# A change to a kernel

A Trainium2 kernel in raw Bass. Each change is traced through the code before it is run; then its result is given, and at the end why.

## The inputs

From the reference program:

~~~python
kernel_name = 'mk_flamingo_gated_d2_seqx_r8_4bec26'
~~~

The reference program's inputs, by name, type and shape:

~~~text
x: float32 [8, 128, 256]
ctx_2048: float32 [8, 128, 256]
g_xattn: float32 [2]
g_ffn: float32 [2]
L0_xattn_time_decay: float32 [256]
L0_xattn_time_first: float32 [256]
L0_ffn_w_gate: float32 [1024, 256]
L0_ffn_w_up: float32 [1024, 256]
L0_ffn_w_down: float32 [256, 1024]
L1_xattn_w: float32 [256]
L1_xattn_u: float32 [256]
L1_ffn_w_gate_up: float32 [1408, 256]
L1_ffn_w_down: float32 [256, 704]
~~~

## The kernel

This version passes the check below. Parts that the changes do not touch are left out, as marked.

~~~python
import numpy as np
import concourse.bass as bass
from concourse import mybir
from contextlib import ExitStack
def flamingo_gated_kernel(nc, x_in, ctx_t, chan, eye, w0, w1_gu, w1_dn, scales, out):
    f32, f16, bf16 = mybir.dt.float32, mybir.dt.float16, mybir.dt.bfloat16
    ALU, ACT, AX = mybir.AluOpType, mybir.ActivationFunctionType, mybir.AxisListType
    B, T, C = x_in.shape
    NCH = C // 128
    TP = T + 1
    W2 = NCH * TP
    HID0 = w0.shape[2] // NCH
    NJ0 = HID0 // 128
    PH = w1_gu.shape[0]
    NJ1 = w1_gu.shape[2]
    HID1 = PH * NJ1
    HALF0, HALF1 = HID0 // 2, HID1 // 2
    ROUND = float(3 * 2 ** 22)
    MAGIC = ROUND + 0x6600
    OFF = -1536.0
    QMAX = 127.0
    LN_EPS = 1e-5
    RMS_EPS = 1e-6
    MIN0 = 1e-5
    MIN1 = 1e-8
    L = B
    ctx = ExitStack()
    with ctx:
        def sb(name, shape, dt=f32):
            return ctx.enter_context(nc.sbuf_tensor(name, shape, dt))
        def pb(name, shape, dt=f32):
            return ctx.enter_context(nc.psum_tensor(name, shape, dt))
        def sem(name):
            return ctx.enter_context(nc.semaphore(name))
        X = sb("X", [128, B, C])
        V = sb("V", [128, B, NCH, TP])
        CH = sb("CH", [128, 12])
        I32 = sb("I32", [128, 128])
        I16 = sb("I16", [128, 128], f16)
# ... lines 40 to 54 left out
        SD = sb("SD", [128, NCH])
        RD = sb("RD", [128, NCH])
# ... lines 57 to 60 left out
        UAB = sb("UAB", [128, 2, 2, NCH])
        AB = sb("AB", [128, 2, 2, 2, NCH])
        DIA = sb("DIA", [128, 2, 2, 2, NCH, 128])
        gate = sb("gate", [128, 4])
        DEC = sb("DEC", [128, 2, 2, NCH, TP])
# ... lines 66 to 69 left out
        wworth = sb("wworth", [128, 6])
        absdump = sb("absdump", [128, HID0])
        ST6 = sb("ST6", [128, 2, 6])
        MV = sb("MV", [128, 2, 2])
        VE = sb("VE", [128, 2, 1])
        RSTD = sb("RSTD", [128, 2, 1])
        K = sb("K", [128, 2, C])
        EG = sb("EG", [128, 2, 2, NCH * TP])
        SC = sb("SC", [128, 2, 2, NCH * TP])
        LN = sb("LN", [128, 2, C])
        R0 = sb("R0", [128, 2, C])
        NR = sb("NR", [128, 2, 2, C])
        Y = sb("Y", [128, 2, C])
        FST6 = sb("FST6", [128, 2, 6])
        FMV = sb("FMV", [128, 2, 2])
        XC = sb("XC", [128, 2, C])
        AX1 = sb("AX1", [128, 2, 1])
        RX1 = sb("RX1", [128, 2, 1])
        QS1 = sb("QS1", [128, 2, 1])
        P1 = sb("P1", [128, 2, 8])
        P2 = sb("P2", [128, 2, 8])
        QX = sb("QX", [128, 2, C])
        XQ = sb("XQ", [128, 2, C], bf16)
        GS = sb("GS", [128, 2, HALF1])
        US = sb("US", [128, 2, HALF1])
        SIL = sb("SIL", [128, 2, HALF0])
        H = sb("H", [128, 2, HID0])
        SQ = sb("SQ", [128, HID0])
        SS = sb("SS", [128, 2, 1])
        AX2 = sb("AX2", [128, 2, 1])
        RX2 = sb("RX2", [128, 2, 1])
        QS2 = sb("QS2", [128, 2, 1])
        HM = sb("HM", [128, 2, HID0])
        HQ = sb("HQ", [128, 2, NJ0, 128], bf16)
        OS = sb("OS", [128, 2, C])
# ... lines 105 to 109 left out
        pT16 = pT[:, :].bitcast(f16)
# ... lines 111 to 134 left out
        s_fbn, s_fmv, s_xc, s_ax1, s_rx1, s_qs1, s_qx, s_xT, s_xq, s_mm, s_gs, s_sil, s_us, s_h = map(sem, (
            "ffn_bn_done", "ffn_meanvar", "x_centred", "x_absmax", "x_recip_absmax", "x_quant_scale", "x_rounded",
            "x_transposed", "x_quantised", "gateup_ready", "gate_scaled", "silu_ready", "up_scaled", "h_ready"))
        s_ax2, s_rx2, s_qs2, s_sq, s_hma, s_hmb, s_hT, s_hq, s_dn, s_os = map(sem, (
            "h_absmax", "h_recip_absmax", "h_quant_scale", "h_sumsq", "h_rounded_act", "h_rounded_pool",
            "h_transposed", "h_quantised", "down_ready", "down_in_units"))
        s_oc = sem("down_scaled")
        s_var, s_rg, s_m1, s_unit, s_usq, s_ms, s_hr, s_rg2, s_m2, s_deq = map(sem, (
            "x_var_eps", "x_rstd_over_guard", "x_magnitude", "x_unit", "x_unit_squared", "h_mean_square", "h_rrms",
            "h_unit_over_guard", "h_magnitude", "down_unit"))
        s_pausev, s_pausep = sem("vector_pauses"), sem("pool_pauses")
        block = ctx.enter_context(nc.Block())
        EDGE = 3
        old, new = [(0, i) for i in range(EDGE)], [(1, i) for i in range(EDGE)]
        INTO_FFN = (old[0], old[1], new[0], old[2], new[1], new[2])
        INTO_WKV = (old[0], new[0], old[1], new[1], old[2], new[2])
        INTO_WKV_VECTOR = (old[0], new[0], new[1], old[1], new[2], old[2])
# ... lines 152 to 164 left out
        def has(m, lag):
            return 0 <= m - lag < L
# ... lines 167 to 193 left out
        def _(pool):
# ... lines 195 to 200 left out
            def wkv(layer):
                def step(s, m):
                    if has(m, 0):
                        p, t = m % 2, s + layer * L
                        done = t + 1
                        pool.wait_ge(s_mv, done)
                        pool.sem_inc(s_pausep, 1)
                        g.tensor_scalar(VE[:, p, :], MV[:, p, 1:2], 1.0, LN_EPS, ALU.mult, ALU.add).then_inc(s_ve, 1)
                        pool.wait_ge(s_ve, done)
                        g.tensor_tensor(RSTD[:, p, :], VE[:, p, :], minus_half[:, :], ALU.pow).then_inc(s_rstd, 1)
                    if has(m, 1):
                        p, t = (m - 1) % 2, s - 1 + layer * L
                        if layer == 0 and m == 1:
                            pool.wait_ge(s_v, 16)
                        if layer == 0 and m == 3:
                            pool.wait_ge(s_vr, 16)
                        v = V[:, s - 1, :, :].rearrange("p c t -> p (c t)")
                        pool.wait_ge(s_exp, t + 1)
                        g.tensor_tensor(EG[:, p, 0, :], EG[:, p, 1, :], v, ALU.mult).then_inc(s_ev, 1)
                    if has(m, 3):
                        p, t = (m - 3) % 2, s - 3 + layer * L
                        pool.wait_ge(s_y, t + 1)
                        g.tensor_tensor(X[:, s - 3, :], X[:, s - 3, :], Y[:, p, :], ALU.add).then_inc(s_xw[layer], 1)
                return step
            def ffn(layer):
                G = MIN0 if layer == 0 else MIN1 * QMAX
                def down_unit(s, m):
                    if has(m, 2):
                        p, t = (m - 2) % 2, s - 2 + layer * L
                        q = P2[:, p, :]
                        rg2 = q[:, 2:3] if layer == 0 else P1[:, p, 6:7]
                        pool.wait_ge(s_ax2, t + 1)
                        if layer == 0:
                            pool.wait_ge(s_rg2, t + 1)
                        else:
                            pool.wait_ge(s_unit, t + 1)
                        pool.sem_inc(s_pausep, 1)
                        g.tensor_scalar(q[:, 3:4], AX2[:, p, :], rg2, 1.0, ALU.mult, ALU.max).then_inc(s_m2, 1)
                        pool.wait_ge(s_m2, t + 1)
                        g.tensor_tensor(q[:, 4:5], q[:, 3:4], wworth[:, 2 + layer:3 + layer], ALU.mult).then_inc(s_deq, 1)
                def step(s, m):
                    if layer == 0 and m == 0:
                        pool.wait_ge(s_wworth, 1)
                    if layer == 1:
                        down_unit(s, m)
                    if has(m, 0):
                        p, t = m % 2, s + layer * L
                        q = P1[:, p, :]
                        mul, add = (1.0 + RMS_EPS, RMS_EPS * LN_EPS) if layer == 0 else (1.0, LN_EPS)
                        pool.wait_ge(s_fmv, t + 1)
                        pool.sem_inc(s_pausep, 1)
                        g.tensor_scalar(q[:, 0:1], FMV[:, p, 1:2], mul * G * G, add * G * G, ALU.mult,
                                        ALU.add).then_inc(s_var, 1)
                        pool.wait_ge(s_var, t + 1)
                        g.tensor_tensor(q[:, 1:2], q[:, 0:1], minus_half[:, :], ALU.pow).then_inc(s_rg, 1)
                    if has(m, 2) and layer == 0:
                        p, t = (m - 2) % 2, s - 2
                        q = P2[:, p, :]
                        pool.wait_ge(s_sq, t + 1)
                        pool.wait_ge(s_usq, t + 1)
                        pool.sem_inc(s_pausep, 1)
                        g.tensor_scalar(q[:, 0:1], SS[:, p, :], P1[:, p, 7:8], RMS_EPS * G * G, ALU.mult,
                                        ALU.add).then_inc(s_ms, 1)
                        pool.wait_ge(s_ms, t + 1)
                        g.tensor_tensor(q[:, 1:2], q[:, 0:1], minus_half[:, :], ALU.pow).then_inc(s_hr, 1)
                        pool.wait_ge(s_hr, t + 1)
                        g.tensor_tensor(q[:, 2:3], q[:, 1:2], P1[:, p, 6:7], ALU.mult).then_inc(s_rg2, 1)
                    if has(m, 2) and layer == 0:
                        p, t = (m - 2) % 2, s - 2
                        pool.wait_ge(s_qs2, t + 1)
                        pool.sem_inc(s_pausep, 1)
                        g.tensor_scalar(HM[:, p, HALF0:HID0], H[:, p, HALF0:HID0], QS2[:, p, :], MAGIC, ALU.mult,
                                        ALU.add).then_inc(s_hmb, 1)
                    if has(m, 1) and layer == 1:
                        p, t = (m - 1) % 2, s - 1 + L
                        for h in range(2):
                            pool.wait_ge(s_sil, 2 * t + h + 1)
                            pool.wait_ge(s_us, 2 * (s - 1) + h + 1)
                            pool.wait_ge(s_hT, t - 1)
                            g.tensor_tensor(H[:, p, h * HALF1:(h + 1) * HALF1], SIL[:, h, 0:HALF1], US[:, h, :],
                                            ALU.mult).then_inc(s_h, 1)
                    if layer == 0:
                        down_unit(s, m)
                    if has(m, 3) and layer == 1:
                        p, t = (m - 3) % 2, s - 3 + L
                        if m == 3:
                            pool.wait_ge(s_sin, 32)
                        pool.wait_ge(s_os, s - 3 + 1)
                        g.tensor_tensor(OS[:, p, :], OS[:, p, :], SDb[:, :], ALU.mult).then_inc(s_oc, 1)
                    if has(m, 0):
                        p, t = m % 2, s + layer * L
                        q = P1[:, p, :]
                        pool.wait_ge(s_ax1, t + 1)
                        pool.wait_ge(s_rg, t + 1)
                        pool.sem_inc(s_pausep, 1)
                        g.tensor_scalar(q[:, 2:3], AX1[:, p, :], q[:, 1:2], 1.0, ALU.mult, ALU.max).then_inc(s_m1, 1)
                        pool.wait_ge(s_m1, t + 1)
                        if layer == 0:
                            g.tensor_tensor(q[:, 5:6], q[:, 2:3], wworth[:, 0:1], ALU.mult)
                            g.tensor_tensor(q[:, 6:7], q[:, 2:3], wworth[:, 1:2], ALU.mult).then_inc(s_unit, 1)
                            pool.wait_ge(s_unit, t + 1)
                            pool.sem_inc(s_pausep, 1)
                            g.tensor_scalar(q[:, 7:8], q[:, 6:7], q[:, 6:7], G * G / HID0, ALU.mult, ALU.mult).then_inc(s_usq, 1)
                        else:
                            g.tensor_tensor(q[:, 5:6], q[:, 2:3], wworth[:, 4:5], ALU.mult)
                            g.tensor_tensor(q[:, 6:7], q[:, 2:3], wworth[:, 5:6], ALU.mult).then_inc(s_unit, 1)
                return step
            def with_weights(step):
                def both(s, m):
                    step(s, m)
                    if m == 0:
                        pool.wait_ge(s_wscale, 1)
                        pool.sem_inc(s_pausep, 1)
                        g.tensor_scalar(W0[:, 2, :], W0[:, 2, :], wscale[:, 2:3], ROUND, ALU.mult,
                                        ALU.add).then_inc(s_wB, 1)
                return both
            def with_d1(step):
                def both(s, m):
                    step(s, m)
                    if m == 2:
                        pool.wait_ge(s_rcp, 2)
                        pool.wait_ge(s_d1, 16)
                        for c in range(NCH):
                            g.tensor_scalar(D1m[:, c, :], D1[:, c, :], RD[:, c:c + 1], MAGIC, ALU.mult,
                                            ALU.add).then_inc(s_d1m, 1)
                return both
            phases(pool, [wkv(0), with_weights(ffn(0)), with_d1(wkv(1)), ffn(1)])
        @block.scalar
        def _(act):
            a = nc.scalar
            act.wait_ge(s_chan, 16)
            a.activation(wexp[:, :], CH[:, 0:2], ACT.Exp).then_inc(s_wexp, 1)
            act.wait_ge(s_wexp, 1)
            a.activation(dec[:, 0, :], wexp[:, :], ACT.Exp, scale=-1.0)
            a.activation(dec[:, 1, :], CH[:, 4:6], ACT.Exp).then_inc(s_d, 1)
            a.activation(gate[:, 0:2], CH[:, 8:10], ACT.Tanh, scale=-1.0)
            a.activation(gate[:, 2:4], CH[:, 10:12], ACT.Tanh).then_inc(s_gate, 1)
            act.wait_ge(s_u, 1)
            a.activation(AB[:, :, 0, :, :], UAB[:, :, :, :], ACT.Exp).then_inc(s_ab, 1)
            def diagonals(layer):
                act.wait_ge(s_gab, 1)
                act.wait_ge(s_eye, 16)
                for kind in range(2):
                    for term in range(2):
                        for c in range(NCH):
                            last = a.activation(DIA[:, layer, kind, term, c, :], I32[:, :], ACT.Copy,
                                                scale=AB[:, layer, kind, term, c:c + 1])
                last.then_inc(s_dia, 1)
            def wkv(layer, weights):
                def step(s, m):
                    if m == layer:
                        a.preload_act_table_set("natural_log_exp_and_others")
                    if layer == 0 and m == 0:
                        diagonals(0)
                    if m == 1:
                        act.wait_ge(s_pads, 1)
                    if has(m, 1):
                        p, t = (m - 1) % 2, s - 1 + layer * L
                        act.wait_ge(s_kT, t + 1)
                        a.activation(EG[:, p, 1, :].rearrange("p (c t) -> p c t", c=NCH)[:, :, 1:TP],
                                     pK[p][:, 0:C].rearrange("p (c t) -> p c t", c=NCH), ACT.Exp).then_inc(s_exp, 1)
                    if layer == 0 and m == 2:
                        diagonals(1)
                    weights(s, m)
                    if has(m, 2):
                        p, t = (m - 2) % 2, s - 2 + layer * L
                        act.wait_ge(s_nd, t + 1)
                        a.activation(LN[:, p, :], pND[p][:, 1, :], ACT.Ln).then_inc(s_ln, 1)
                        act.wait_ge(s_ln, t + 1)
                        a.activation(R0[:, p, :], LN[:, p, :], ACT.Exp, scale=-1.0).then_inc(s_r0, 1)
                return step
            def abs_piece(s, m):
                if 2 <= m < L:
                    matrix_loaded = {2: 0, 4: 1, 5: 2}
                    if m in matrix_loaded:
                        act.wait_ge(s_w0[matrix_loaded[m]], 16)
                    w = W0[:, :, :].rearrange("p m n -> p (m n)")
                    a.activation(absdump[:, :], w[:, bass.ds((s - 2) * HID0, HID0)], ACT.Abs,
                                 accum_out=wabs[:, bass.ds(s - 2, 1)]).then_inc(s_abs, 1)
            def w1_block(s, m):
                if has(m, 2):
                    p = (m - 2) % 2
                    act.wait_ge(s_w1t, s - 1)
                    src = pB[p][:, 0:4 * PH].rearrange("q (a n) -> q a n", a=4)
                    a.activation(W1q[:, :, :, bass.ds(s - 2, 1)].rearrange("q a n j -> q a (n j)"), src, ACT.Copy,
                                 bias=OFF).then_inc(s_w1q, 1)
                if has(m, 0):
                    p = m % 2
                    if m == 0:
                        act.wait_ge(s_rcp, 1)
                        act.wait_ge(s_magic, 1)
                    for h in range(2):
                        last = a.activation(W1m[:, p, h, :], W1[:, h, s, :], ACT.Identity,
                                            scale=R1[:, bass.ds(s + h * NJ1, 1)], bias=magic[0:PH, :])
                    last.then_inc(s_w1m, 1)
                if m == 3:
                    for c in range(NCH):
                        act.wait_ge(s_d1t, c + 1)
                        a.activation(D1q[:, :, c:C:NCH], pD[c][0:PH, :].rearrange("q (j n) -> q j n", j=NJ1),
                                     ACT.Copy, bias=OFF).then_inc(s_d1q, 1)
            def ffn(layer):
                half = HALF0 if layer == 0 else HALF1
                def silu(s, m, h):
                    if has(m, 1):
                        p, t = (m - 1) % 2, s - 1 + layer * L
                        act.wait_ge(s_unit, t + 1)
                        if layer == 0:
                            act.wait_ge(s_mm, 2 * t + h + 1)
                            src = pP[h][:, 0, 0:half]
                        else:
                            act.wait_ge(s_gs, 2 * (s - 1) + h + 1)
                            src = GS[:, h, :]
                        a.activation(SIL[:, h, 0:half], src, ACT.Silu, scale=P1[:, p, 5:6]).then_inc(s_sil, 1)
                def x_evacuate(s, m):
                    if has(m, 1) and layer == 1:
                        p, t = (m - 1) % 2, s - 1 + L
                        act.wait_ge(s_xT, t + 1)
                        a.activation(XQ[:, p, :], pT16[:, 0:C], ACT.Copy, bias=OFF).then_inc(s_xq, 1)
                def down_units(s, m):
                    if has(m, 3) and layer == 1:
                        p, t = (m - 3) % 2, s - 3 + L
                        act.wait_ge(s_deq, t + 1)
                        act.wait_ge(s_dn, t + 1)
                        if m >= L:
                            act.wait_ge(s_xf[1], s - 4)
                        a.activation(OS[:, p, :], pO[:, 0:C], ACT.Copy, scale=P2[:, p, 4:5]).then_inc(s_os, 1)
                def h_round(s, m):
                    if has(m, 2):
                        p, t = (m - 2) % 2, s - 2 + layer * L
                        n = HALF0 if layer == 0 else HID1
                        act.wait_ge(s_qs2, t + 1)
                        a.activation(HM[:, p, 0:n], H[:, p, 0:n], ACT.Copy, scale=QS2[:, p, :], bias=MAGIC).then_inc(s_hma, 1)
                def x_round(s, m):
                    if has(m, 0):
                        p, t = m % 2, s + layer * L
                        act.wait_ge(s_qs1, t + 1)
                        a.activation(QX[:, p, :], XC[:, p, :], ACT.Copy, scale=QS1[:, p, :], bias=MAGIC).then_inc(s_qx, 1)
                def h_evacuate(s, m):
                    if has(m, 2):
                        p, t = (m - 2) % 2, s - 2 + layer * L
                        k = 128 if layer == 0 else PH
                        act.wait_ge(s_hT, t + 1)
                        a.activation(HQ[0:k, p, :, :], pH[0:k, :, :], ACT.Copy, bias=OFF).then_inc(s_hq, 1)
                def h_squares(s, m):
                    if has(m, 1) and layer == 0:
                        p, t = (m - 1) % 2, s - 1
                        act.wait_ge(s_h, 2 * t + 2)
                        a.activation(SQ[:, :], H[:, p, :], ACT.Square, accum_out=SS[:, p, :]).then_inc(s_sq, 1)
                def step(s, m):
                    x_evacuate(s, m)
                    if layer == 1:
                        h_round(s, m)
                    silu(s, m, 0)
                    down_units(s, m)
                    silu(s, m, 1)
                    if layer == 0:
                        h_round(s, m)
                    x_round(s, m)
                    if m == 0:
                        a.preload_act_table_set("silu_and_others")
                    h_evacuate(s, m)
                    h_squares(s, m)
                return step
            def w0_sign(w):
                if w < 2:
                    act.wait_ge(s_wA, w + 1)
                else:
                    act.wait_ge(s_wB, 1)
                a.activation(W0q[:, w, :], W0[:, w, :], ACT.Sign, bias=unround[:, :]).then_inc(s_w0q, 1)
            def with_signs(step, signs):
                def both(s, m):
                    step(s, m)
                    if m in signs:
                        w0_sign(signs[m])
                return both
            phases(act, [with_signs(wkv(0, abs_piece), {L: 0, L + 1: 1}), with_signs(ffn(0), {1: 2}), wkv(1, w1_block),
                         ffn(1)])
        @block.vector
        def _(dve):
# ... lines 480 to 485 left out
            v.tensor_scalar(UAB[:, :, 0, :], u, 0.0, -1.0, ALU.max, ALU.mult)
            v.tensor_scalar(UAB[:, :, 1, :], u, 0.0, None, ALU.min).then_inc(s_u, 1)
            def wkv(layer):
                def step(s, m):
                    if has(m, 1):
                        p, t = (m - 1) % 2, s - 1 + layer * L
                        dve.wait_ge(s_rstd, t + 1)
                        v.tensor_scalar(K[:, p, :], X[:, s - 1, :], MV[:, p, 0:1], RSTD[:, p, :], ALU.subtract,
                                        ALU.mult).then_inc(s_k, 1)
                    if has(m, 0):
                        p, t = m % 2, s + layer * L
                        if layer == 0:
                            if m == 0:
                                dve.wait_ge(s_x0, 16)
                            if m == 2:
                                dve.wait_ge(s_xr, 16)
                        else:
                            dve.wait_ge(s_xf[0], s + 1)
                        v.bn_stats(ST6[:, p, :], X[:, s, :]).then_inc(s_bn, 1)
                    if has(m, 2):
                        p, t = (m - 2) % 2, s - 2 + layer * L
                        dve.wait_ge(s_ev, t + 1)
                        if m == 2:
                            dve.wait_ge(s_dec, layer + 1)
                        v.tensor_tensor_scan(out=SC[:, p, :, :].rearrange("p k n -> p (k n)"),
                                             data0=DEC[:, layer, :, :, :].rearrange("p k c t -> p (k c t)"),
                                             data1=EG[:, p, :, :].rearrange("p k n -> p (k n)"),
                                             initial=0.0, op0=ALU.mult, op1=ALU.add).then_inc(s_scan, 1)
                    if has(m, 0):
                        p, t = m % 2, s + layer * L
                        dve.wait_ge(s_bn, t + 1)
                        dve.sem_inc(s_pausev, 1)
                        v.bn_aggr(MV[:, p, :], ST6[:, p, :]).then_inc(s_mv, 1)
                        if layer == 0 and m == 0:
                            consts()
                    if has(m, 3):
                        p, t = (m - 3) % 2, s - 3 + layer * L
                        dve.wait_ge(s_r0, t + 1)
                        v.tensor_tensor(NR[:, p, :, :], pND[p][:, :, :], R0[:, p, None, :].to_broadcast([128, 2, C]),
                                        ALU.mult).then_inc(s_nr, 1)
                    if has(m, 3):
                        p, t = (m - 3) % 2, s - 3 + layer * L
                        dve.wait_ge(s_nr, t + 1)
                        v.scalar_tensor_tensor(out=Y[:, p, :], in0=NR[:, p, 1, :], scalar=-2.0, in1=NR[:, p, 0, :],
                                               op0=ALU.add, op1=ALU.mult).then_inc(s_y, 1)
                    if layer == 0 and m in (1, 2):
                        multipliers(m - 1)
                return step
            def multipliers(layer):
                for c in range(NCH):
                    last = v.tensor_scalar(DEC[:, layer, :, c, 2:TP],
                                           ones[:, 0:2 * (TP - 2)].rearrange("p (k t) -> p k t", k=2),
                                           dec[:, layer, c:c + 1], None, ALU.mult)
                last.then_inc(s_dec, 1)
            def consts():
                dve.wait_ge(s_gate, 1)
                dve.wait_ge(s_ab, 1)
                for layer in range(2):
                    last = v.tensor_scalar(AB[:, layer, 1, :, :], AB[:, layer, 0, :, :], gate[:, layer:layer + 1],
                                           None, ALU.mult)
                last.then_inc(s_gab, 1)
                dve.wait_ge(s_ones, 1)
                dve.wait_ge(s_cst, 1)
                dve.wait_ge(s_d, 1)
                dve.wait_ge(s_eye, 16)
                v.tensor_copy(I16[:, :], I32[:, :]).then_inc(s_i16, 1)
            def w1_rowmax(h):
                if h == 0:
                    dve.wait_ge(s_w1, 16)
                v.tensor_reduce(S1[:, h * NJ1:(h + 1) * NJ1], W1[:, h, :, :], AX.X, ALU.max,
                                apply_absolute_value=True).then_inc(s_amx, 1)
            def ffn(layer):
                half = HALF0 if layer == 0 else HALF1
                def stats(s, m):
                    if has(m, 0):
                        p, t = m % 2, s + layer * L
                        dve.wait_ge(s_xw[layer], s + 1)
                        v.bn_stats(FST6[:, p, :], X[:, s, :]).then_inc(s_fbn, 1)
                def meanvar(s, m):
                    if has(m, 0):
                        p, t = m % 2, s + layer * L
                        dve.wait_ge(s_fbn, t + 1)
                        dve.sem_inc(s_pausev, 1)
                        v.bn_aggr(FMV[:, p, :], FST6[:, p, :]).then_inc(s_fmv, 1)
                def centre(s, m):
                    if has(m, 0):
                        p, t = m % 2, s + layer * L
                        dve.wait_ge(s_fmv, t + 1)
                        v.tensor_scalar(XC[:, p, :], X[:, s, :], FMV[:, p, 0:1], None, ALU.subtract).then_inc(s_xc, 1)
                def x_absmax(s, m):
                    if has(m, 0):
                        p, t = m % 2, s + layer * L
                        dve.wait_ge(s_xc, t + 1)
                        v.tensor_reduce(AX1[:, p, :], XC[:, p, :], AX.X, ALU.max,
                                        apply_absolute_value=True).then_inc(s_ax1, 1)
                def x_recip(s, m):
                    if has(m, 0):
                        p, t = m % 2, s + layer * L
                        dve.wait_ge(s_ax1, t + 1)
                        v.reciprocal(RX1[:, p, :], AX1[:, p, :]).then_inc(s_rx1, 1)
                def x_scale(s, m):
                    if has(m, 0):
                        p, t = m % 2, s + layer * L
                        dve.wait_ge(s_rg, t + 1)
                        dve.wait_ge(s_rx1, t + 1)
                        v.tensor_scalar(QS1[:, p, :], RX1[:, p, :], P1[:, p, 1:2], QMAX, ALU.min, ALU.mult).then_inc(s_qs1, 1)
                def x_evacuate(s, m):
                    if has(m, 1) and layer == 0:
                        p, t = (m - 1) % 2, s - 1
                        dve.wait_ge(s_xT, t + 1)
                        v.tensor_scalar(XQ[:, p, :], pT16[:, 0:C], OFF, None, ALU.add).then_inc(s_xq, 1)
                def gate_scaled(s, m, h):
                    if has(m, 1):
                        p, t = (m - 1) % 2, s - 1 + L
                        if m == 1 and h == 0:
                            dve.wait_ge(s_sin, 32)
                        dve.wait_ge(s_mm, 2 * t + h + 1)
                        v.tensor_tensor(GS[:, h, :], pP[h][:, 0, 0:half], S1b[:, h, :], ALU.mult).then_inc(s_gs, 1)
                def up_scaled(s, m, h):
                    if has(m, 1):
                        v.tensor_tensor(US[:, h, :], pP[h][:, 1, 0:half], S1b[:, 2 + h, :], ALU.mult).then_inc(s_us, 1)
                def product(s, m, h):
                    if has(m, 1):
                        p, t = (m - 1) % 2, s - 1
                        if m >= 3:
                            dve.wait_ge(s_hT, t - 1)
                        dve.wait_ge(s_mm, 2 * t + h + 1)
                        dve.wait_ge(s_sil, 2 * t + h + 1)
                        v.tensor_tensor(H[:, p, h * half:(h + 1) * half], SIL[:, h, 0:half], pP[h][:, 1, 0:half],
                                        ALU.mult).then_inc(s_h, 1)
                def h_absmax(s, m):
                    if has(m, 2):
                        p, t = (m - 2) % 2, s - 2 + layer * L
                        dve.wait_ge(s_h, 2 * t + 2)
                        v.tensor_reduce(AX2[:, p, :], H[:, p, 0:2 * half], AX.X, ALU.max,
                                        apply_absolute_value=True).then_inc(s_ax2, 1)
                def h_recip(s, m):
                    if has(m, 2):
                        p, t = (m - 2) % 2, s - 2 + layer * L
                        dve.wait_ge(s_ax2, t + 1)
                        v.reciprocal(RX2[:, p, :], AX2[:, p, :]).then_inc(s_rx2, 1)
                def h_scale(s, m):
                    if has(m, 2):
                        p, t = (m - 2) % 2, s - 2 + layer * L
                        dve.wait_ge(s_rg2 if layer == 0 else s_unit, t + 1)
                        dve.wait_ge(s_rx2, t + 1)
                        rg2 = P2[:, p, 2:3] if layer == 0 else P1[:, p, 6:7]
                        v.tensor_scalar(QS2[:, p, :], RX2[:, p, :], rg2, QMAX, ALU.min, ALU.mult).then_inc(s_qs2, 1)
                def residual(s, m):
                    if has(m, 3) and layer == 0:
                        p, t = (m - 3) % 2, s - 3
                        dve.wait_ge(s_deq, t + 1)
                        dve.wait_ge(s_dn, t + 1)
                        v.scalar_tensor_tensor(out=X[:, s - 3, :], in0=pO[:, 0:C], scalar=P2[:, p, 4:5], in1=X[:, s - 3, :],
                                               op0=ALU.mult, op1=ALU.add).then_inc(s_xf[0], 1)
                    if has(m, 4) and layer == 1:
                        p = (m - 4) % 2
                        dve.wait_ge(s_oc, s - 4 + 1)
                        v.tensor_tensor(X[:, s - 4, :], X[:, s - 4, :], OS[:, p, :], ALU.add).then_inc(s_xf[1], 1)
                def step(s, m):
                    stats(s, m)
                    x_evacuate(s, m)
                    meanvar(s, m)
                    h_absmax(s, m)
                    h_recip(s, m)
                    centre(s, m)
                    if layer == 0:
                        x_absmax(s, m)
                        if m in (1, 2):
                            w1_rowmax(m - 1)
                        product(s, m, 0)
                        h_scale(s, m)
                        x_recip(s, m)
                        x_scale(s, m)
                        product(s, m, 1)
                        residual(s, m)
                    else:
                        h_scale(s, m)
                        x_absmax(s, m)
                        gate_scaled(s, m, 0)
                        x_recip(s, m)
                        up_scaled(s, m, 0)
                        x_scale(s, m)
                        gate_scaled(s, m, 1)
                        up_scaled(s, m, 1)
                        residual(s, m)
                return step
            def w1_scales():
                dve.wait_ge(s_amx, 2)
                v.tensor_scalar(S1[:, :], S1[:, :], 1.0 / QMAX, MIN1, ALU.mult, ALU.max).then_inc(s_scl, 1)
                dve.wait_ge(s_scl, 1)
                v.reciprocal(R1[:, :], S1[:, :]).then_inc(s_rcp, 1)
            def d1_scales():
                dve.wait_ge(s_d1, 16)
                v.tensor_reduce(SD[:, :], D1[:, :, :], AX.X, ALU.max, apply_absolute_value=True).then_inc(s_amx, 1)
                dve.wait_ge(s_amx, 3)
                v.tensor_scalar(SD[:, :], SD[:, :], 1.0 / QMAX, MIN1, ALU.mult, ALU.max).then_inc(s_scl, 1)
                dve.wait_ge(s_scl, 2)
                v.reciprocal(RD[:, :], SD[:, :]).then_inc(s_rcp, 1)
            def w0_sums():
                dve.wait_ge(s_abs, 6)
                pairs = wabs[:, :].rearrange("p (m a) -> p m a", a=2)
                v.tensor_tensor(wsum[:, :], pairs[:, :, 0], pairs[:, :, 1], ALU.add).then_inc(s_wsum, 1)
            def w0_means():
                dve.wait_ge(s_wtot, 1)
                v.tensor_scalar(wmean[:, :], pP[0][:, 0, 0:3], 1.0 / (HID0 * C), 1e-5, ALU.mult, ALU.max).then_inc(s_wmean, 1)
                dve.wait_ge(s_wmean, 1)
                v.reciprocal(wscale[:, :], wmean[:, :]).then_inc(s_wscale, 1)
                v.tensor_scalar(wworth[:, 0:2], wmean[:, 0:2], MIN0 / QMAX, None, ALU.mult)
                v.tensor_scalar(wworth[:, 2:3], wmean[:, 2:3], gate[:, 2:3], MIN0 / QMAX, ALU.mult, ALU.mult)
                v.tensor_scalar(wworth[:, 3:4], gate[:, 3:4], MIN1, None, ALU.mult)
                v.memset(wworth[:, 4:5], MIN1)
                v.memset(wworth[:, 5:6], 1.0 / QMAX).then_inc(s_wworth, 1)
                dve.wait_ge(s_wscale, 1)
            def w0_round(w):
                v.tensor_scalar(W0[:, w, :], W0[:, w, :], wscale[:, w:w + 1], ROUND, ALU.mult, ALU.add).then_inc(s_wA, 1)
            def with_w0(step):
                def both(s, m):
                    if m == L:
                        w0_sums()
                    step(s, m)
                    if m == L:
                        w0_means()
                        w0_round(0)
                    if m == L + 1:
                        w0_round(1)
                return both
            def with_scales(step):
                def both(s, m):
                    step(s, m)
                    if m == L:
                        w1_scales()
                    if m == L + 1:
                        d1_scales()
                return both
            phases(dve, [with_w0(wkv(0)), with_scales(ffn(0)), wkv(1), ffn(1)], INTO_WKV_VECTOR)
        @block.tensor
        def _(pe):
            n = nc.tensor
            pe.wait_ge(s_eye, 16)
            pe.wait_ge(s_i16, 1)
            def wkv(layer, weights):
                def step(s, m):
                    if has(m, 1):
                        p, t = (m - 1) % 2, s - 1 + layer * L
                        pe.wait_ge(s_k, t + 1)
                        for c in range(NCH):
                            last = n.transpose(pK[p][:, c * 128:(c + 1) * 128], K[:, p, c * 128:(c + 1) * 128], I32[:, :])
                        last.then_inc(s_kT, 1)
                    if has(m, 2):
                        p, t = (m - 2) % 2, s - 2 + layer * L
                        if m == 2:
                            pe.wait_ge(s_dia, layer + 1)
                        pe.wait_ge(s_scan, t + 1)
                        for kind in (1, 0):
                            for c in range(NCH):
                                o = pND[p][:, kind, c * 128:(c + 1) * 128]
                                n.matmul(o, SC[:, p, kind, c * TP:c * TP + T], DIA[:, layer, 1 - kind, 0, c, :],
                                         start=True, stop=False)
                                last = n.matmul(o, EG[:, p, kind, c * TP + 1:(c + 1) * TP],
                                                DIA[:, layer, 1 - kind, 1, c, :], start=False, stop=True)
                        last.then_inc(s_nd, 1)
                    weights(s, m)
                return step
            def w1_block(s, m):
                if has(m, 1):
                    p = (m - 1) % 2
                    if m >= 3:
                        pe.wait_ge(s_w1q, s - 2)
                    pe.wait_ge(s_w1m, s)
                    low = W1m[:, p, :, :].rearrange("p h c -> p (h c)").bitcast(f16)
                    for c in range(NCH):
                        for h in range(2):
                            o = (c * 2 + h) * PH
                            i = 2 * (h * C + c * 128)
                            last = n.transpose(pB[p][:, o:o + PH], low[:, i:i + 256:2], I16[0:PH, 0:PH])
                    last.then_inc(s_w1t, 1)
                if m == 3:
                    for c in range(NCH):
                        pe.wait_ge(s_d1m, c + 1)
                        low = D1m[:, c, :].bitcast(f16)
                        for j in range(NJ1):
                            last = n.transpose(pD[c][0:PH, j * 128:(j + 1) * 128], low[:, 2 * j * PH:2 * (j + 1) * PH:2],
                                               I16[:, :])
                        last.then_inc(s_d1t, 1)
            def ffn(layer):
                half = HALF0 if layer == 0 else HALF1
                nj, k = (NJ0, 128) if layer == 0 else (NJ1, PH)
                def weight(kind, c, h):
                    if layer == 0:
                        o = c * HID0 + h * half
                        return W0q[:, kind, o:o + half]
                    w = W1q[:, c * 2 + kind, :, :].rearrange("p n j -> p (n j)")
                    return w[:, h * half:(h + 1) * half]
                def down(j):
                    return W0q[:, 2, j * C:(j + 1) * C] if layer == 0 else D1q[:, j, :]
                def step(s, m):
                    if has(m, 1):
                        p, t = (m - 1) % 2, s - 1 + layer * L
                        if layer == 0 and m == 1:
                            pe.wait_ge(s_w0q, 2)
                            pe.wait_ge(s_wmean, 1)
                        if layer == 1 and m == 1:
                            pe.wait_ge(s_w1q, NJ1)
                            pe.wait_ge(s_d1q, NCH)
                        pe.wait_ge(s_xq, t + 1)
                        for h in range(2):
                            if m > 1:
                                pe.wait_ge(s_h, 2 * t + h - 1)
                            for kind in range(2):
                                for c in range(NCH):
                                    last = n.matmul(pP[h][:, kind, 0:half], XQ[:, p, c * 128:(c + 1) * 128],
                                                    weight(kind, c, h), start=c == 0, stop=c == NCH - 1)
                            last.then_inc(s_mm, 1)
                    if has(m, 3):
                        p, t = (m - 3) % 2, s - 3 + layer * L
                        pe.wait_ge(s_hq, t + 1)
                        if m > 3:
                            if layer == 0:
                                pe.wait_ge(s_xf[0], s - 3)
                            else:
                                pe.wait_ge(s_os, s - 3)
                        if layer == 0 and m == 3:
                            pe.wait_ge(s_w0q, 3)
                        for j in range(nj):
                            last = n.matmul(pO[:, 0:C], HQ[0:k, p, j, :], down(j), start=j == 0, stop=j == nj - 1)
                        last.then_inc(s_dn, 1)
                    if has(m, 2):
                        p, t = (m - 2) % 2, s - 2 + layer * L
                        pe.wait_ge(s_hma, t + 1)
                        low = HM[:, p, :].bitcast(f16)
                        for j in range(nj):
                            if layer == 0 and j == nj // 2:
                                pe.wait_ge(s_hmb, t + 1)
                            last = n.transpose(pH[0:k, j, :], low[:, 2 * j * k:2 * (j + 1) * k:2], I16[:, :])
                        last.then_inc(s_hT, 1)
                    if has(m, 0):
                        p, t = m % 2, s + layer * L
                        pe.wait_ge(s_qx, t + 1)
                        low = QX[:, p, :].bitcast(f16)
                        for c in range(NCH):
                            last = n.transpose(pT16[:, c * 128:(c + 1) * 128], low[:, c * 256:(c + 1) * 256:2], I16[:, :])
                        last.then_inc(s_xT, 1)
                return step
            def with_total(step):
                def both(s, m):
                    if m == L:
                        pe.wait_ge(s_wsum, 1)
                        n.matmul(pP[0][:, 0, 0:3], ones[:, 0:128], wsum[:, :], start=True, stop=True).then_inc(s_wtot, 1)
                    step(s, m)
                return both
            phases(pe, [with_total(wkv(0, lambda s, m: None)), ffn(0), wkv(1, w1_block), ffn(1)])
def kernel(**inputs):
    import concourse.bacc as bacc
    from concourse.bass_utils import run_bass_kernel_spmd
    a = {k: np.asarray(v) for k, v in inputs.items()}
    def chunks(v):
        return v.reshape(2, 128).T
# ... lines 844 to 864 left out
    args = [nc.dram_tensor(k, v.shape, mybir.dt.from_np(v.dtype), kind="ExternalInput").ap() for k, v in data.items()]
    out = nc.dram_tensor("out", a["x"].shape, mybir.dt.float32, kind="ExternalOutput").ap()
    scales = nc.dram_tensor("scales", (2 * hid1 + width,), mybir.dt.float32, kind="Internal").ap()
# ... lines 868 to 871 left out
~~~

## The check

Each version is built for the chip and then run in the instruction-level simulator with its race detector on. The run must end, and the outputs must be finite and agree with the reference within bounds. A version can fail by a data race, a semaphore race, a deadlock, NaN or inf, wrong values, a read of memory that it has not written, or a refusal by the build. The simulator fills memory that was never written with NaN and refuses most reads of bytes that still belong to an earlier tile.

## Change 1, to the kernel above

~~~diff
--- before.py
+++ after.py
@@ -224,25 +224,39 @@
                 return step
             def ffn(layer):
                 G = MIN0 if layer == 0 else MIN1 * QMAX
+                def x_unit(s, m):
+                    if has(m, 0):
+                        p, t = m % 2, s + layer * L
+                        q = P1[:, p, :]
+                        pool.wait_ge(s_ax1, t + 1)
+                        pool.wait_ge(s_rg, t + 1)
+                        pool.sem_inc(s_pausep, 1)
+                        g.tensor_scalar(q[:, 2:3], AX1[:, p, :], q[:, 1:2], 1.0, ALU.mult, ALU.max).then_inc(s_m1, 1)
+                        pool.wait_ge(s_m1, t + 1)
+                        if layer == 0:
+                            g.tensor_tensor(q[:, 5:6], q[:, 2:3], wworth[:, 0:1], ALU.mult)
+                            g.tensor_tensor(q[:, 6:7], q[:, 2:3], wworth[:, 1:2], ALU.mult).then_inc(s_unit, 1)
+                            pool.wait_ge(s_unit, t + 1)
+                            pool.sem_inc(s_pausep, 1)
+                            g.tensor_scalar(q[:, 7:8], q[:, 6:7], q[:, 6:7], G * G / HID0, ALU.mult, ALU.mult).then_inc(s_usq, 1)
+                        else:
+                            g.tensor_tensor(q[:, 5:6], q[:, 2:3], wworth[:, 4:5], ALU.mult).then_inc(s_unit, 1)
                 def down_unit(s, m):
                     if has(m, 2):
                         p, t = (m - 2) % 2, s - 2 + layer * L
                         q = P2[:, p, :]
-                        rg2 = q[:, 2:3] if layer == 0 else P1[:, p, 6:7]
                         pool.wait_ge(s_ax2, t + 1)
-                        if layer == 0:
-                            pool.wait_ge(s_rg2, t + 1)
-                        else:
-                            pool.wait_ge(s_unit, t + 1)
+                        pool.wait_ge(s_rg2, t + 1)
                         pool.sem_inc(s_pausep, 1)
-                        g.tensor_scalar(q[:, 3:4], AX2[:, p, :], rg2, 1.0, ALU.mult, ALU.max).then_inc(s_m2, 1)
+                        g.tensor_scalar(q[:, 3:4], AX2[:, p, :], q[:, 2:3], 1.0, ALU.mult, ALU.max).then_inc(s_m2, 1)
                         pool.wait_ge(s_m2, t + 1)
                         g.tensor_tensor(q[:, 4:5], q[:, 3:4], wworth[:, 2 + layer:3 + layer], ALU.mult).then_inc(s_deq, 1)
                 def step(s, m):
                     if layer == 0 and m == 0:
                         pool.wait_ge(s_wworth, 1)
-                    if layer == 1:
-                        down_unit(s, m)
+                    if has(m, 1) and layer == 1:
+                        p, t = (m - 1) % 2, s - 1 + L
+                        g.tensor_tensor(P2[:, p, 2:3], P1[:, p, 2:3], wworth[:, 5:6], ALU.mult).then_inc(s_rg2, 1)
                     if has(m, 0):
                         p, t = m % 2, s + layer * L
                         q = P1[:, p, :]
@@ -271,6 +285,9 @@
                         pool.sem_inc(s_pausep, 1)
                         g.tensor_scalar(HM[:, p, HALF0:HID0], H[:, p, HALF0:HID0], QS2[:, p, :], MAGIC, ALU.mult,
                                         ALU.add).then_inc(s_hmb, 1)
+                    if layer == 1:
+                        x_unit(s, m)
+                        down_unit(s, m)
                     if has(m, 1) and layer == 1:
                         p, t = (m - 1) % 2, s - 1 + L
                         for h in range(2):
@@ -287,23 +304,8 @@
                             pool.wait_ge(s_sin, 32)
                         pool.wait_ge(s_os, s - 3 + 1)
                         g.tensor_tensor(OS[:, p, :], OS[:, p, :], SDb[:, :], ALU.mult).then_inc(s_oc, 1)
-                    if has(m, 0):
-                        p, t = m % 2, s + layer * L
-                        q = P1[:, p, :]
-                        pool.wait_ge(s_ax1, t + 1)
-                        pool.wait_ge(s_rg, t + 1)
-                        pool.sem_inc(s_pausep, 1)
-                        g.tensor_scalar(q[:, 2:3], AX1[:, p, :], q[:, 1:2], 1.0, ALU.mult, ALU.max).then_inc(s_m1, 1)
-                        pool.wait_ge(s_m1, t + 1)
-                        if layer == 0:
-                            g.tensor_tensor(q[:, 5:6], q[:, 2:3], wworth[:, 0:1], ALU.mult)
-                            g.tensor_tensor(q[:, 6:7], q[:, 2:3], wworth[:, 1:2], ALU.mult).then_inc(s_unit, 1)
-                            pool.wait_ge(s_unit, t + 1)
-                            pool.sem_inc(s_pausep, 1)
-                            g.tensor_scalar(q[:, 7:8], q[:, 6:7], q[:, 6:7], G * G / HID0, ALU.mult, ALU.mult).then_inc(s_usq, 1)
-                        else:
-                            g.tensor_tensor(q[:, 5:6], q[:, 2:3], wworth[:, 4:5], ALU.mult)
-                            g.tensor_tensor(q[:, 6:7], q[:, 2:3], wworth[:, 5:6], ALU.mult).then_inc(s_unit, 1)
+                    if layer == 0:
+                        x_unit(s, m)
                 return step
             def with_weights(step):
                 def both(s, m):
@@ -411,11 +413,6 @@
                             act.wait_ge(s_gs, 2 * (s - 1) + h + 1)
                             src = GS[:, h, :]
                         a.activation(SIL[:, h, 0:half], src, ACT.Silu, scale=P1[:, p, 5:6]).then_inc(s_sil, 1)
-                def x_evacuate(s, m):
-                    if has(m, 1) and layer == 1:
-                        p, t = (m - 1) % 2, s - 1 + L
-                        act.wait_ge(s_xT, t + 1)
-                        a.activation(XQ[:, p, :], pT16[:, 0:C], ACT.Copy, bias=OFF).then_inc(s_xq, 1)
                 def down_units(s, m):
                     if has(m, 3) and layer == 1:
                         p, t = (m - 3) % 2, s - 3 + L
@@ -447,15 +444,17 @@
                         act.wait_ge(s_h, 2 * t + 2)
                         a.activation(SQ[:, :], H[:, p, :], ACT.Square, accum_out=SS[:, p, :]).then_inc(s_sq, 1)
                 def step(s, m):
-                    x_evacuate(s, m)
                     if layer == 1:
+                        x_round(s, m)
                         h_round(s, m)
-                    silu(s, m, 0)
-                    down_units(s, m)
-                    silu(s, m, 1)
-                    if layer == 0:
+                        silu(s, m, 0)
+                        silu(s, m, 1)
+                        down_units(s, m)
+                    else:
+                        silu(s, m, 0)
+                        silu(s, m, 1)
                         h_round(s, m)
-                    x_round(s, m)
+                        x_round(s, m)
                     if m == 0:
                         a.preload_act_table_set("silu_and_others")
                     h_evacuate(s, m)
@@ -590,8 +589,8 @@
                         dve.wait_ge(s_rx1, t + 1)
                         v.tensor_scalar(QS1[:, p, :], RX1[:, p, :], P1[:, p, 1:2], QMAX, ALU.min, ALU.mult).then_inc(s_qs1, 1)
                 def x_evacuate(s, m):
-                    if has(m, 1) and layer == 0:
-                        p, t = (m - 1) % 2, s - 1
+                    if has(m, 1):
+                        p, t = (m - 1) % 2, s - 1 + layer * L
                         dve.wait_ge(s_xT, t + 1)
                         v.tensor_scalar(XQ[:, p, :], pT16[:, 0:C], OFF, None, ALU.add).then_inc(s_xq, 1)
                 def gate_scaled(s, m, h):
@@ -627,10 +626,9 @@
                 def h_scale(s, m):
                     if has(m, 2):
                         p, t = (m - 2) % 2, s - 2 + layer * L
-                        dve.wait_ge(s_rg2 if layer == 0 else s_unit, t + 1)
+                        dve.wait_ge(s_rg2, t + 1)
                         dve.wait_ge(s_rx2, t + 1)
-                        rg2 = P2[:, p, 2:3] if layer == 0 else P1[:, p, 6:7]
-                        v.tensor_scalar(QS2[:, p, :], RX2[:, p, :], rg2, QMAX, ALU.min, ALU.mult).then_inc(s_qs2, 1)
+                        v.tensor_scalar(QS2[:, p, :], RX2[:, p, :], P2[:, p, 2:3], QMAX, ALU.min, ALU.mult).then_inc(s_qs2, 1)
                 def residual(s, m):
                     if has(m, 3) and layer == 0:
                         p, t = (m - 3) % 2, s - 3
@@ -646,10 +644,10 @@
                     stats(s, m)
                     x_evacuate(s, m)
                     meanvar(s, m)
-                    h_absmax(s, m)
-                    h_recip(s, m)
                     centre(s, m)
                     if layer == 0:
+                        h_absmax(s, m)
+                        h_recip(s, m)
                         x_absmax(s, m)
                         if m in (1, 2):
                             w1_rowmax(m - 1)
@@ -658,17 +656,18 @@
                         x_recip(s, m)
                         x_scale(s, m)
                         product(s, m, 1)
-                        residual(s, m)
                     else:
+                        x_absmax(s, m)
+                        h_absmax(s, m)
+                        x_recip(s, m)
+                        h_recip(s, m)
+                        x_scale(s, m)
                         h_scale(s, m)
-                        x_absmax(s, m)
                         gate_scaled(s, m, 0)
-                        x_recip(s, m)
                         up_scaled(s, m, 0)
-                        x_scale(s, m)
                         gate_scaled(s, m, 1)
                         up_scaled(s, m, 1)
-                        residual(s, m)
+                    residual(s, m)
                 return step
             def w1_scales():
                 dve.wait_ge(s_amx, 2)
@@ -810,6 +809,13 @@
                         for j in range(nj):
                             last = n.matmul(pO[:, 0:C], HQ[0:k, p, j, :], down(j), start=j == 0, stop=j == nj - 1)
                         last.then_inc(s_dn, 1)
+                    if has(m, 0):
+                        p, t = m % 2, s + layer * L
+                        pe.wait_ge(s_qx, t + 1)
+                        low = QX[:, p, :].bitcast(f16)
+                        for c in range(NCH):
+                            last = n.transpose(pT16[:, c * 128:(c + 1) * 128], low[:, c * 256:(c + 1) * 256:2], I16[:, :])
+                        last.then_inc(s_xT, 1)
                     if has(m, 2):
                         p, t = (m - 2) % 2, s - 2 + layer * L
                         pe.wait_ge(s_hma, t + 1)
@@ -819,13 +825,6 @@
                                 pe.wait_ge(s_hmb, t + 1)
                             last = n.transpose(pH[0:k, j, :], low[:, 2 * j * k:2 * (j + 1) * k:2], I16[:, :])
                         last.then_inc(s_hT, 1)
-                    if has(m, 0):
-                        p, t = m % 2, s + layer * L
-                        pe.wait_ge(s_qx, t + 1)
-                        low = QX[:, p, :].bitcast(f16)
-                        for c in range(NCH):
-                            last = n.transpose(pT16[:, c * 128:(c + 1) * 128], low[:, c * 256:(c + 1) * 256:2], I16[:, :])
-                        last.then_inc(s_xT, 1)
                 return step
             def with_total(step):
                 def both(s, m):
~~~

### Trace

1. Hunks in order.
 a. Pool: new `x_unit` helper. Layer 1 writes `P1` columns 2 and 5, and `s_unit` moves to the column 5 write; column 6 is dropped.
 b. Pool `down_unit`: both layers wait `s_rg2` and read `P2[:, p, 2:3]`.
 c. Pool `step`: layer 1 gains a `tensor_tensor` from `P1` column 2 to `P2` column 2, incrementing `s_rg2`. `x_unit` and `down_unit` now precede the products in layer 1; layer 0 keeps its order.
 d. Scalar: `x_evacuate` goes. In layer 1 `x_round` comes first, then `h_round`, both `silu`, `down_units`.
 e. Vector: `x_evacuate` serves both layers (`pT16`, `XQ`, `s_xq`). `h_scale` reads `P2` column 2. The step is reordered.
 f. Tensor: the `pT16` transposes now precede the `pH` transposes, in both layers.

2. New names and values. Is `P2[:, p, 2:3]` written before use in layer 1? At m=1 the write uses p=0 and reads `P1[:, 0, 2:3]`, made by the `s_m1` instruction at m=0. Pool executed `pool.wait_ge(s_m1, t + 1)` for it there. `wworth[:, 5:6]` is covered by `pool.wait_ge(s_wworth, 1)`. The product is the value column 6 used to hold. All operands are SBUF, so Pool may take them, and no remaining layer-1 line reads `P1` column 6.

3. Counts. Layer 0 raises `s_rg2` to L. Layer 1, m=1 makes it L+1. At m=2, `h_scale` and `down_unit` have t=L and wait for L+1, which was issued at Pool m=1. At m=L the last increment gives 2L, and m=L+1 waits for 2L. `s_unit` still rises once per token, and `silu` scales by column 5, the instruction that now carries it. `s_xq` still has one increment per token; the layer-0 and layer-1 increments both come from Vector, in order.

4. Overwriting `P2` column 2. At Pool step m=4 token 3 writes slot 1, last used by token 1. Readers of token 1 are `down_unit` and `h_scale`, both at m=3. The first is on Pool and is followed by `pool.wait_ge(s_m2, t + 1)`. Is `h_scale` ordered? Pool m=3 waits `s_sil` for token 2. Scalar m=3 issued `h_round` of token 1 before that `silu`, behind `act.wait_ge(s_qs2, t + 1)`, which `h_scale` raises. Scalar is strict FIFO, so the read is finished. At the last write, m=L, the products of m=L-1 supply the same link.

5. Overwriting `P1` column 5, now earlier. At m=3 token 3 writes slot 1; token 1's `silu` reads slot 1. Pool m=2 waited for both `s_sil` halves of token 1 before its products, so moving `x_unit` ahead of the m=3 products uncovers nothing. For column 2, the copy of token 1 ran on Pool at m=2. At m=3 Pool waits on `s_var`, from a later Pool instruction over the same partitions. Each core handles its own partitions in order, so the copy precedes the overwrite.

6. `AX1`: `h_scale` used to wait `s_unit` before `x_absmax`; what replaces that? Vector at m=4 writes slot 0 last read by `x_unit` of token 2. Vector m=3 executed `dve.wait_ge(s_rg, t + 1)` for token 3, and that `pow` follows `x_unit` of token 2 on Pool. `AX2`: Vector m=4 takes token 2, needing `s_h` from Pool m=3; the reader of token 0 was `down_unit` at Pool m=2. Both are ordered.

7. The removed Scalar wait on `s_xT`. `x_round` of token 3 overwrites `QX` slot 1, read by the transpose of token 1. It waits `s_qs1`, raised after Vector m=3 passed `x_evacuate` of token 2, hence `s_xT` for token 2. `XC` is covered likewise: `centre` at m=3 follows the wait on `s_xT` of token 2, whose `x_round` is after token 1's. `XQ` slot 0, token 2, Vector m=3: the matmuls of token 0 were waited through `s_mm` in `gate_scaled` at m=1. `QS2` slot 0 for token 2 follows `s_h` of token 2, hence `s_sil` of token 2, issued after `h_round` of token 0.

8. `pT16` and PSUM banks. Tensor writes token s after its own step passed `s_xq` for s-1, so the contents are safe. Now `pH` of token s-2 may be written while Vector reads `pT16` of token s. The PSUM declarations are left out; could they share a bank? In the passing order Tensor wrote `pH` and then `pT16` with no wait on `s_hq` between, while Scalar could read `pH`. In layer 0 it could also write `pT16` while Vector's `residual` read `pO`. A shared bank would have been a conflict there, so the printed order of a passing version indicates separate banks. Vector reading `pT16` beside Scalar reading `pO` or `pH` therefore touches different banks. The f16 read is element aligned and the output is SBUF.

9. Other overwrites. `P2` column 4: Pool waits `s_os` of token s-3 at step m before token s-1 rewrites it at m+1. `OS`: for m<L, `down_units` follows both `silu`, which wait `s_gs` of step m, raised after the previous step's `residual`; for m≥L the `s_xf[1]` wait stands. `HM` is guarded by `h_evacuate`'s wait on `s_hT`. `GS`, `US` and `SIL` keep the chain `s_h`, matmul, `s_mm`. `pO` keeps its wait on `s_os`.

10. Deadlock, layer 1, middle step m=4. Vector `x_evacuate` of token 3 needs `s_xT` from Tensor m=3. `x_absmax` feeds Pool `x_unit`. `h_absmax` of token 2 needs Pool m=3. `x_scale` needs `s_rg` from Pool m=4, issued before `x_unit`. Scalar `x_round` needs only that, `h_round` needs `h_scale`, and `silu` needs `s_gs`, which needs Tensor's matmuls of token 3 (`s_xq` from Vector m=4, `s_h` from Pool m=3). Tensor's down matmuls of token 1 need `s_hq` and `s_os` from Scalar m=3. The `pT16` transpose needs `x_round`, first on Scalar, and `pH` needs `h_round`. Pool products wait `s_hT` of token 1, from Tensor m=3. `s_oc` for token 0 comes from Pool m=3. No arc goes back.

11. Layer 0 and the edges. Tensor waits `s_qx` before `s_hma` and `s_hmb`; `x_round` depends on neither `s_hT` nor `s_hq` of that step, and `h_evacuate` comes later. `phases` is left out; under the printed `INTO_FFN`, (0,0), (0,1), (1,0), (0,2), (1,1), Scalar's new step 0 waits `s_qs1` from Vector's new step 0, also ahead of (0,2). Vector's (1,1) evacuation follows Tensor's (1,0). At m=1 and m=2 the missing tokens are excluded by `has`. In the tail m=L+1, `down_unit` and `h_scale` find `s_rg2` at 2L.

12. Weighing. No fault was found. The riskiest new access is the early write of `P2[:, p, 2:3]`, closed by Pool's `pool.wait_ge(s_sil, 2 * t + h + 1)` of the previous step together with `h_round` preceding `silu`. Residual doubt lies in the unseen PSUM allocation and `phases`. The forecast is that the version passes.

Verdict before the run: it passes the check (chance of passing: 89 in 100).

### Result

The version passed the check.

## Why change 1 passed

A near version failed with a data race:

~~~text
RaceCondition: Single-core race (core 0)
READ(P1) without proper synchronization with prior op WRITE(P1) which is Pool instruction #189, but this READ is only synchronized with Pool instructions through #187.
Prior Instruction I-547 :  PL TensorTensor out=[dt.float32@P1_set+6:[[16, 128], [1, 1]]] in=[dt.float32@P1_set+2:[[16, 128], [1, 1]], dt.float32@wworth_set+5:[[6, 128], [1, 1]]] op=AluOpType.mult  update:S[x_unit]++1
[cut]
~~~

From that version to this one (the hunks that bear on the fault; 2 others are left out):

~~~diff
--- before.py
+++ after.py
@@ -241,18 +241,13 @@
                             g.tensor_scalar(q[:, 7:8], q[:, 6:7], q[:, 6:7], G * G / HID0, ALU.mult, ALU.mult).then_inc(s_usq, 1)
                         else:
-                            g.tensor_tensor(q[:, 5:6], q[:, 2:3], wworth[:, 4:5], ALU.mult)
-                            g.tensor_tensor(q[:, 6:7], q[:, 2:3], wworth[:, 5:6], ALU.mult).then_inc(s_unit, 1)
+                            g.tensor_tensor(q[:, 5:6], q[:, 2:3], wworth[:, 4:5], ALU.mult).then_inc(s_unit, 1)
                 def down_unit(s, m):
                     if has(m, 2):
                         p, t = (m - 2) % 2, s - 2 + layer * L
                         q = P2[:, p, :]
-                        rg2 = q[:, 2:3] if layer == 0 else P1[:, p, 6:7]
                         pool.wait_ge(s_ax2, t + 1)
-                        if layer == 0:
-                            pool.wait_ge(s_rg2, t + 1)
-                        else:
-                            pool.wait_ge(s_unit, t + 1)
+                        pool.wait_ge(s_rg2, t + 1)
                         pool.sem_inc(s_pausep, 1)
-                        g.tensor_scalar(q[:, 3:4], AX2[:, p, :], rg2, 1.0, ALU.mult, ALU.max).then_inc(s_m2, 1)
+                        g.tensor_scalar(q[:, 3:4], AX2[:, p, :], q[:, 2:3], 1.0, ALU.mult, ALU.max).then_inc(s_m2, 1)
                         pool.wait_ge(s_m2, t + 1)
                         g.tensor_tensor(q[:, 4:5], q[:, 3:4], wworth[:, 2 + layer:3 + layer], ALU.mult).then_inc(s_deq, 1)
@@ -260,4 +255,7 @@
                     if layer == 0 and m == 0:
                         pool.wait_ge(s_wworth, 1)
+                    if has(m, 1) and layer == 1:
+                        p, t = (m - 1) % 2, s - 1 + L
+                        g.tensor_tensor(P2[:, p, 2:3], P1[:, p, 2:3], wworth[:, 5:6], ALU.mult).then_inc(s_rg2, 1)
                     if has(m, 0):
                         p, t = m % 2, s + layer * L
@@ -629,8 +627,7 @@
                     if has(m, 2):
                         p, t = (m - 2) % 2, s - 2 + layer * L
-                        dve.wait_ge(s_rg2 if layer == 0 else s_unit, t + 1)
+                        dve.wait_ge(s_rg2, t + 1)
                         dve.wait_ge(s_rx2, t + 1)
-                        rg2 = P2[:, p, 2:3] if layer == 0 else P1[:, p, 6:7]
-                        v.tensor_scalar(QS2[:, p, :], RX2[:, p, :], rg2, QMAX, ALU.min, ALU.mult).then_inc(s_qs2, 1)
+                        v.tensor_scalar(QS2[:, p, :], RX2[:, p, :], P2[:, p, 2:3], QMAX, ALU.min, ALU.mult).then_inc(s_qs2, 1)
                 def residual(s, m):
                     if has(m, 3) and layer == 0:
~~~

Layer 1 now calls `x_unit(s, m)` before `down_unit(s, m)`. At step m the first writes P1 slot `m % 2` and the second handles the token of two steps earlier, whose slot `(m - 2) % 2` is the same. Any value of the older token must therefore leave P1 first.

The line that does this is `g.tensor_tensor(P2[:, p, 2:3], P1[:, p, 2:3], wworth[:, 5:6], ALU.mult).then_inc(s_rg2, 1)`. It runs one step after the token's `x_unit` and before the next `x_unit` on that slot. `down_unit` and `h_scale` then read P2 behind `s_rg2`.

The near version kept the product in `P1[:, p, 6:7]` and waited on `s_unit` for the older token, a count met long before. The message names that column 6 write, `update:S[x_unit]++1`, as #189, with the read ordered only through #187. The reader is cut off; likely it is `down_unit` on Pool. #187 fits the instruction raising `s_m1`, then column 5, then column 6. Besides the race, that read would take the newer token's value (not run to an output).

The starting kernel was protected in layer 1 on both readers of that column: Pool ran `down_unit` first, and Vector ran `h_scale` before `x_absmax`, whose `s_ax1` the P1 writes of columns 2, 5 and 6 wait for. The deciding rule, that a read must be synchronized with the latest write of its bytes, comes from the message; the slot collision comes from the code.

The trace in hindsight. The forecast was right. Step 2 decided it, closing the near fault with no remaining layer-1 reader of P1 column 6. Steps 4 and 5 then order the P2 and P1 overwrites. The trace never states that `x_unit` and `down_unit` share a P1 slot, which is why the copy exists. The counts recompute: `s_rg2` reaches L+1 at m=1 and 2L at m=L, and P2 slot 1 goes from token 1 to token 3. Step 8 inferred separate PSUM banks from the passing order because the declarations are left out, and step 11 leaned on the left-out `phases`. The simulator pass settles both doubts for the checker; no chip run is shown.

To carry over. When a producer moves ahead of a consumer of an older token in a two-slot buffer, check whether both use the same slot, and whether the consumer's wait covers the newest write rather than the older token's count.
